# A change to a kernel

A Trainium2 kernel in raw Bass. Each change is traced through the code before it is run; then its result is given, and at the end why.

## The inputs

The reference program's inputs, by name, type and shape:

~~~text
x: float32 [16, 128, 256]
ctx_512: float32 [16, 128, 64]
L0_attn_Wk: float32 [256, 256]
L0_attn_bk: float32 [256]
L0_attn_Wv: float32 [256, 256]
L0_attn_bv: float32 [256]
L0_attn_Wr: float32 [256, 256]
L0_attn_br: float32 [256]
L0_attn_Wo: float32 [256, 256]
L0_attn_bo: float32 [256]
L0_attn_tmk: float32 [1, 1, 256]
L0_attn_tmv: float32 [1, 1, 256]
L0_attn_tmr: float32 [1, 1, 256]
L0_attn_time_decay: float32 [256]
L0_attn_time_first: float32 [256]
L0_ffn_rn_pre1: float32 [256]
L0_ffn_rn_pre2: float32 [256]
L0_ffn_rn_post1: float32 [256]
L0_ffn_rn_post2: float32 [256]
L0_ffn_rn_post: float32 [256]
L0_ffn_w_gate: float32 [256, 1024]
L0_ffn_w_up: float32 [256, 1024]
L0_ffn_w_down: float32 [1024, 256]
L0_ffn_router_w: float32 [256, 8]
L0_ffn_router_scale: float32 [256]
L0_ffn_per_expert_scale: float32 [8]
L0_ffn_we_gate: float32 [8, 256, 128]
L0_ffn_we_up: float32 [8, 256, 128]
L0_ffn_we_down: float32 [8, 128, 256]
L1_attn_Wq: float32 [2048, 256]
L1_attn_Wk: float32 [512, 256]
L1_attn_Wv: float32 [512, 256]
L1_attn_Wo: float32 [256, 2048]
L1_attn_qn_w: float32 [128]
L1_attn_kn_w: float32 [128]
L1_xattn_Wq: float32 [256, 256]
L1_xattn_Wkv_expand: float32 [512, 64]
L1_xattn_Wout: float32 [256, 256]
L1_ffn_w_gate: float32 [1024, 256]
L1_ffn_w_up: float32 [1024, 256]
L1_ffn_w_down: float32 [256, 1024]
~~~

## The kernel

This version passes the check below. Parts that the changes do not touch are left out, as marked.

~~~python
from contextlib import ExitStack
import numpy as np
import concourse.bass as bass
from concourse import mybir
ALU = mybir.AluOpType
ACT = mybir.ActivationFunctionType
AX = mybir.AxisListType
F32 = mybir.dt.float32
BF16 = mybir.dt.bfloat16
F32R = mybir.dt.float32r
I32 = mybir.dt.int32
P = 128
NB = 16
D = 256
KC = D // P
GB = 4
NG = NB // GB
# ... lines 18 to 46 left out
CONST = {}
_at = 0
for _name, _n in (("ident", P), ("cos", P), ("sin", P), ("window", P), ("causal", P),
# ... lines 50 to 75 left out
def rounds(engine, one):
    one(0, True, False)
    with engine.Fori(1, NG - 1) as g:
        one(g, False, False)
    one(NG - 1, False, True)
def load(nc, net):
    sp, dram = nc.sync, net.dram
    def load_x(g):
        sp.dma_start(net.x[:, GB * g:GB * g + GB, :],
                     dram["x"].rearrange("b t d -> t b d")[:, GB * g:GB * g + GB, :]).then_inc(net.in_x[g], 16)
# ... lines 86 to 91 left out
    for g in range(1, NG):
# ... lines 93 to 127 left out
def scale_of(pool, own, net, scratch, aggregated, ready, first, end, widen=1.0):
# ... lines 129 to 133 left out
    for first, end in ((0, head), (head, NB)):
        scale_of(pool, own, net, scratch, aggregated, ready, first, end)
def rwkv(nc, net, sem):
    with ExitStack() as ctx:
# ... lines 138 to 153 left out
        ps = ctx.enter_context(nc.psum_tensor("rw_psum", [P, 8, BANK], F32))
# ... lines 155 to 172 left out
        out_ready = sem("rw_out_ready")
        added = sem("rw_added")
# ... lines 175 to 179 left out
            load(nc, net)
            sp.wait_ge(net.keys_split, 4)
            sp.wait_ge(net.zeroed, 1)
            for t in range(2):
                set_keys(sp, net, t)
            sp.dma_start(net.later_keys[:].bitcast(F32), net.dram["ctx_keys"][:, 4:NB, :]).then_inc(net.keys_in[2], 16)
        def tokens(tile, back=0, c=None):
            rows = tile[:, 0:KC * GB * ROW].rearrange("p (g w) -> p g w", w=ROW)[:, :, 1 - back:ROW - back]
            return rows if c is None else rows[:, GB * c:GB * c + GB, :]
        def chunk(tile, c, at=0):
            return tile[:, CHUNK * c + at:CHUNK * c + at + CHUNK]
        def before(name, c=None):
            return tokens(state[name], 0, c)
        def pads(tile):
            return tile[:, 0:KC * GB * ROW].rearrange("p (g w) -> p g w", w=ROW)[:, :, 0:1]
        def by_row(tile, c=None):
            rows = tile[:].rearrange("p c (j t) -> p (c j) t", t=P)
            return rows if c is None else rows[:, GB * c:GB * c + GB, :]
        def by_pair(tile, i):
            return tile[:, :, 2 * P * i:2 * P * i + 2 * P]
        def out_bank(g):
            return 2 if g == NG - 1 else 0
        def col(base, c):
            return net.fvec[:, base + c:base + c + 1]
        @block.gpsimd
        def _(pool):
            own = Own(pool, own_pool)
            pool.memset(decay[:], 0.0).then_inc(preset, 1)
            for tile, value in ((h_high.bitcast(F32), 0.0), (h_low.bitcast(F32), 0.0), (k, FAR),
                                (e1, 0.0), (e2, 0.0), (e2v, 0.0)):
                pool.memset(pads(tile), value).then_inc(preset, 1)
            own.did(pool.memset(net.half[:], -0.5))
            own.wait(own.n)
            scale_of(pool, own, net, scratch, aggregated, rstd_ready, 0, GB)
            pool.memset(net.ones[:], 1.0).then_inc(preset, 1)
            for first, end in ((GB, 2 * GB), (2 * GB, NB)):
                scale_of(pool, own, net, scratch, aggregated, rstd_ready, first, end)
            pool.wait_ge(net.keys_in[0], 16)
            pool.wait_ge(net.in_const, 16)
            keys_own = Own(pool, net.own_keys)
            split_keys(pool, keys_own, net, 0)
            pool.wait_ge(net.keys_in[1], 16)
            for t in range(1, 4):
                split_keys(pool, keys_own, net, t)
            pool.wait_ge(normed, 1)
            scale_of(pool, own, net, scratch, first_aggregated, first_rstd, 0, GB, float(HD))
        @block.tensor
        def _(pe):
            def turn(g):
                pe.wait_ge(normed, g + 1)
                need(pe, added, GB * (g - 2))
                need(pe, lowered, KC * g)
                for c in range(KC):
                    for j in range(GB):
                        mm = pe.transpose(ps[:, c, j * P:j * P + P], h_tok[:, j, c * P:c * P + P], ident)
                mm.then_inc(turned, 1)
            def project(g, m):
                first = isinstance(g, int) and g == 0
                for oc in range(KC):
                    need(pe, taken, 3 * KC * (g - 1) + KC * m + oc + 1)
                    bank = ps[:, 2 + 2 * m + oc, :].rearrange("p (j t) -> p j t", t=P)
                    pe.wait_ge(padded, KC * (g + 1))
                    for step, (w, h) in enumerate(((w_high, h_high), (w_low, h_high), (w_high, h_low))):
                        if first:
                            pe.wait_ge((w_rounded, w_split, w_split)[step], 2 * KC * (m + 1))
                        if step == 2:
                            pe.wait_ge(lowered, KC * (g + 1))
                        for now in range(2):
                            for c in range(KC):
                                mm = pe.matmul(bank, w[:, m, now, c, oc * P:oc * P + P], tokens(h, 1 - now, c),
                                               start=(step == 0 and now == 0 and c == 0),
                                               stop=(step == 2 and now == 1 and c == KC - 1))
                    mm.then_inc(projected, 1)
            def bias(g):
                if g == NG - 1:
                    pe.wait_ge(taken, 3 * KC * g + KC)
                else:
                    pe.wait_ge(lowered, KC * min(g + 3, NG))
                    need(pe, added, GB * g)
                bo = net.rows[0:1, ROWS["L0_attn_bo"]].unsqueeze(1).broadcast_to([1, 2, D])
# ... lines 260 to 265 stand in the diff
                    for c in range(KC):
                        mm = pe.matmul(ps[:, out_bank(g) + j // 2, (j % 2) * D:(j % 2) * D + D],
                                       rw[:, c, j * P:j * P + P],
                                       net.rwkv_w[:, 3, c, :], start=False, stop=(j % 2 == 1 and c == KC - 1))
                    if j % 2 == 1:
                        mm.then_inc(out_ready, 1)
            ident = net.const[:, CONST["ident"]]
            pe.wait_ge(net.in_const, 16)
            pe.wait_ge(preset, 8)
            def one(g, first, last):
                if not last:
                    turn(g + 1)
                    project(g + 1, 0)
                if first:
                    pe.wait_ge(net.in_rwkv[3], 16)
                    pe.wait_ge(net.in_rows, 16)
                else:
                    bias(g - 1)
                    output(g - 1)
                if not last:
                    project(g + 1, 1)
                    project(g + 1, 2)
            turn(0)
            for m in range(3):
                project(0, m)
            for g in range(NG):
                one(g, g == 0, g == NG - 1)
            bias(NG - 1)
            output(NG - 1)
        @block.scalar
        def _(act):
            own = Own(act, own_act)
            def round_w(m):
                act.wait_ge(net.in_rwkv[m], 16)
                for now in range(2):
                    for c in range(KC):
                        factor = col(TMK + 2 * m, c) if now else keep[:, KC * m + c:KC * m + c + 1]
                        act.activation(w_high[:, m, now, c, :], net.rwkv_w[:, m, c, :], ACT.Copy,
                                       scale=factor).then_inc(w_rounded, 1)
            def normalise(g):
                need(act, turned, g)
                for j in range(GB):
                    b = GB * g + j
                    h = act.activation(h_tok[:, j, :], net.x[:, b, :], ACT.Identity,
                                       bias=shift[:, bass.ds(b, 1)], scale=net.rstd[:, bass.ds(b, 1)])
                h.then_inc(normed, 1)
            def pad_h(g):
                act.wait_ge(turned, g + 1)
                need(act, projected, 3 * KC * g)
                for c in range(KC):
                    act.activation(tokens(h_high, 0, c), ps[:, c, :].rearrange("p (j t) -> p j t", t=P),
                                   ACT.Copy).then_inc(padded, 1)
            def take(g, m):
                tile, func, bias, scale, read, times = (
                    (k, ACT.Identity, lambda c: col(BK, c), 1.0, z_ready, KC),
                    (v, ACT.Identity, lambda c: col(BV, c), 1.0, v_read, 1),
                    (er, ACT.Exp, lambda c: neg_br[:, c:c + 1], -1.0, er_read, 1))[m]
                need(act, read, times * g)
                for c in range(KC):
                    act.wait_ge(projected, 3 * KC * g + KC * m + c + 1)
# ... lines 326 to 331 stand in the diff
                    own.did(act.activation(tokens(e2, 0, c), by_row(z, c), ACT.Relu,
                                           bias=neg_decay[:, c:c + 1], scale=-1.0))
                for c in range(KC):
                    own.did(act.activation(tokens(e1, 0, c), by_row(z, c), ACT.Relu, bias=exp_decay[:, c:c + 1]))
                own.wait(own.n - KC)
                act.activation(tokens(e2), tokens(e2), ACT.Exp, scale=-1.0).then_inc(weight, 1)
                own.wait()
                act.activation(tokens(e1), tokens(e1), ACT.Exp, scale=-1.0).then_inc(weight, 1)
                act.wait_ge(capped, KC * (g + 1))
                act.activation(rho[:], rho[:], ACT.Exp).then_inc(weight, 1)
            act.wait_ge(net.in_fvec, 16)
            act.activation(exp_decay[:], net.fvec[:, DECAY:DECAY + KC], ACT.Exp).then_inc(decay_exp, 1)
            act.wait_ge(constants, 2)
            round_w(0)
            act.wait_ge(shift_ready, 1)
            normalise(0)
            act.wait_ge(preset, 8)
            pad_h(0)
            round_w(1)
            round_w(2)
            act.wait_ge(decay_exp, 2)
            take(0, 0)
            act.wait_ge(shift_ready, 2)
            normalise(1)
            take(0, 1)
            weigh(0)
            take(0, 2)
# ... lines 359 to 364 stand in the diff
                    normalise(g + 1)
                take(g, 1)
                weigh(g)
                take(g, 2)
# ... lines 369 to 374 stand in the diff
        @block.vector
        def _(dve):
            own = Own(dve, own_dve)
            def scan(g):
                for c in range(KC):
                    dve.wait_ge(taken, 3 * KC * g + c + 1)
                    own.did(dve.tensor_tensor_scan(chunk(state["pp"], c, 1), chunk(decay, c), chunk(k, c), FAR,
                                                   ALU.add, ALU.max))
                for c in range(KC):
                    own.wait(own.n - KC + 1 + c)
                    dve.tensor_tensor(by_row(z, c), tokens(k, 0, c), before("pp", c),
                                      ALU.subtract).then_inc(z_ready, 1)
                for c in range(KC):
                    dve.wait_ge(z_ready, KC * g + c + 1)
                    dve.tensor_scalar(rho[:, c, :], z[:, c, :], col(FIRST, c), CAP,
                                      ALU.add, ALU.min).then_inc(capped, 1)
            def lower(g):
                for c in range(KC):
                    dve.wait_ge(padded, KC * g + c + 1)
                    need(dve, projected, 3 * KC * g)
                    dve.tensor_tensor(tokens(h_low, 0, c), ps[:, c, :].rearrange("p (j t) -> p j t", t=P),
                                      tokens(h_high, 0, c).bitcast(F32), ALU.subtract).then_inc(lowered, 1)
            def divide(g):
                dve.wait_ge(er_read, g + 1)
                for i in range(2):
                    own.did(dve.reciprocal(by_pair(den, i), by_pair(den, i)))
                    own.wait()
                    need(dve, out_ready, 2 * g - 1 + i)
                    dve.tensor_tensor(by_pair(rw, i), by_pair(num, i), by_pair(den, i),
                                      ALU.mult).then_inc(rw_ready, 1)
            def accumulate(g):
                dve.wait_ge(weight, 3 * g + 1)
                dve.wait_ge(taken, 3 * KC * g + 2 * KC)
                dve.tensor_tensor(tokens(e2v), tokens(e2), tokens(v), ALU.mult).then_inc(e2v_ready, 1)
                dve.wait_ge(weight, 3 * g + 2)
                own.did(dve.tensor_tensor_scan(state["bb"][:, 1:], e1[:], e2[:], 0.0, ALU.mult, ALU.add))
                dve.wait_ge(e2v_ready, g + 1)
                own.did(dve.tensor_tensor_scan(state["aa"][:, 1:], e1[:], e2v[:], 0.0, ALU.mult, ALU.add))
                dve.wait_ge(weight, 3 * g + 3)
                own.wait(own.n - 1)
                own.did(dve.tensor_tensor(by_row(den), before("bb"), by_row(rho), ALU.add))
                own.wait(own.n - 1)
                dve.tensor_tensor(tokens(e2v), by_row(rho), tokens(v), ALU.mult).then_inc(v_read, 1)
                own.wait()
                dve.wait_ge(taken, 3 * KC * (g + 1))
                dve.scalar_tensor_tensor(by_row(den), tokens(er), 1.0, by_row(den), ALU.add,
                                         ALU.mult).then_inc(er_read, 1)
# ... lines 422 to 437 stand in the diff
                dve.wait_ge(shift_ready, 1)
                for b in range(GB):
                    dve.bn_aggr(net.mean_var[:, b, :], net.stats[:, b, :]).then_inc(first_aggregated, 1)
            def statistics(g):
                dve.wait_ge(net.in_x[g], 16)
                for b in range(GB * g, GB * g + GB):
                    own.did(dve.bn_stats(net.stats[:, b, :], net.x[:, b, :]))
                own.wait()
                for b in range(GB * g, GB * g + GB):
                    dve.bn_aggr(net.mean_var[:, b, :], net.stats[:, b, :]).then_inc(aggregated, 1)
            def find_shift(first, end):
                dve.wait_ge(aggregated, end)
                dve.scalar_tensor_tensor(shift[:, first:end], net.mean_var[:, first:end, 0], -1.0,
                                         net.rstd[:, first:end], ALU.mult, ALU.mult).then_inc(shift_ready, 1)
            def split_w(m):
                dve.wait_ge(net.in_rwkv[m], 16)
                for now in range(2):
                    for c in range(KC):
                        factor = col(TMK + 2 * m, c) if now else keep[:, KC * m + c:KC * m + c + 1]
                        dve.wait_ge(w_rounded, 2 * KC * m + KC * now + c + 1)
                        dve.scalar_tensor_tensor(w_low[:, m, now, c, :], net.rwkv_w[:, m, c, :], factor,
                                                 w_high[:, m, now, c, :].bitcast(F32), ALU.mult,
                                                 ALU.subtract).then_inc(w_split, 1)
            dve.wait_ge(net.in_fvec, 16)
            dve.tensor_scalar(neg_br[:], net.fvec[:, BR:BR + KC], -1.0, None, ALU.mult).then_inc(constants, 1)
            dve.tensor_scalar(keep[:], net.fvec[:, TMK:TMK + 3 * KC], -1.0, 1.0, ALU.mult,
                              ALU.add).then_inc(constants, 1)
            statistics(0)
            dve.wait_ge(decay_exp, 1)
            dve.tensor_scalar(neg_decay[:], exp_decay[:], -1.0, None, ALU.mult).then_inc(decay_exp, 1)
            dve.wait_ge(constants, 2)
            dve.wait_ge(rstd_ready, 1)
            find_shift(0, GB)
            split_w(0)
            dve.wait_ge(preset, 8)
            for c in range(KC):
                own.did(dve.tensor_scalar(tokens(decay, 0, c), tokens(decay, 0, c), exp_decay[:, c:c + 1], -1.0,
                                          ALU.add, ALU.mult))
            own.did(dve.memset(pads(decay), FAR))
            lower(0)
            split_w(1)
            statistics(1)
            split_w(2)
            dve.wait_ge(rstd_ready, 2)
            find_shift(GB, 2 * GB)
            dve.wait_ge(shift_ready, 2)
            own.wait()
            own.again()
            def one(g, first, last):
                scan(g)
                if first:
                    for later in range(2, NG):
                        statistics(later)
                    dve.wait_ge(rstd_ready, 3)
                    find_shift(2 * GB, NB)
                else:
                    divide(g - 1)
# ... lines 495 to 510 stand in the diff
    def unit(self, t, u):
        last = isinstance(t, int) and t == NB - 1
        return (self.units + 1) * t + u + 1 + (u + self.lag > self.at and not last)
    def head(self, t):
        if isinstance(t, int) and t == 0:
            return 0
        return (self.units + 1) * t - self.units + self.at - self.lag + 1
    def unit_bank(self, t, s, u):
        return self.unit(t if isinstance(t, int) else s + 2, u) % 2
    def head_bank(self, t, s):
        return self.head(t if isinstance(t, int) else s + 2) % 2
def pairs(engine, one, steps=NB):
    for s in range(2):
        one(s, s, s == 0, False)
    with engine.Fori(1, steps // 2 - 1) as p:
        for s in range(2):
            one(2 * p + s, s, False, False)
    for s in range(2):
        one(steps - 2 + s, s, False, s == 1)
def earlier(t, s, u, n, units):
    return (t, s, u - n) if u >= n else (t - 1, 1 - s, u - n + units)
def gqa(nc, net, sem):
    VW, HALVES, LEAD = 32, 2 * NB, 3
    FOLD = 4
    SLOTS, KEYS = 6, 4
    WIDEN = float(HD)
    PARTS = 4
    TR, O = 6, 7
    with ExitStack() as ctx:
        def sb(name, shape, dt=F32):
            return ctx.enter_context(nc.sbuf_tensor(name, shape, dt))
        h_tok = sb("gq_h_tok", [P, 2, D])
        h_parts = sb("gq_h_parts", [P, 2, KV_HEADS * 4, PARTS, HD], F32R)
        h_t = sb("gq_h_t", [P, SLOTS, BANK], F32R)
        kbd = net.kbd
        values = sb("gq_values", [P, 2, KV_HEADS, VW])
        least = sb("gq_least", [P, 2, 2, 4, 4])
        least_parts = sb("gq_least_parts", [P, 2, 4, P], F32R)
        least_t = sb("gq_least_t", [P, 2, BANK], F32R)
        chosen, minus = sb("gq_chosen", [P, 2]), sb("gq_minus", [P, 2, P], F32R)
        weights_t = sb("gq_weights_t", [P, 8, BANK])
        out_t = sb("gq_out_t", [P, 2, BANK])
        rsum, out = sb("gq_rsum", [P, 2, 4, 4]), sb("gq_out", [P, 2, 4, 4, HD])
        scratch, scratch2 = sb("gq_scratch", [P, NB]), sb("gq_scratch2", [P, NB])
        ps = ctx.enter_context(nc.psum_tensor("gq_psum", [P, 8, BANK], F32))
        aggregated = sem("gq_aggregated")
        rstd_ready = sem("gq_rstd")
        keys_in, keys_split, keys_set = net.keys_in, net.keys_split, net.keys_set
        h_split = sem("gq_h_split")
        tables_set = sem("gq_tables_set")
        ones_set, chosen_set = sem("gq_ones_set"), sem("gq_chosen_set")
        values_in = sem("gq_values_in")
        normed = sem("gq_normed")
        h_turned, h_taken = sem("gq_h_turned"), sem("gq_h_taken")
        scored = sem("gq_scored")
        topped = sem("gq_topped")
        least_high, least_split = sem("gq_least_high"), sem("gq_least_split")
        least_turned, least_taken = sem("gq_least_turned"), sem("gq_least_taken")
        shifted = sem("gq_shifted")
        weighed = sem("gq_weighed")
        attended = sem("gq_attended")
        out_taken = sem("gq_out_taken")
        out_turned = sem("gq_out_turned")
        inverted = sem("gq_inverted")
        out_read = sem("gq_out_read")
        added = sem("gq_added")
        own_pool = sem("gq_own_pool")
        aggregated_ffn, rstd_ffn = sem("gq_aggregated_ffn"), sem("gq_rstd_ffn")
        block = ctx.enter_context(nc.Block("gqa"))
        def out_bank(n):
            return {HALVES - 3: 0, HALVES - 2: 1}.get(n, O)
        def set_by(t):
            return 64 * (t // 2) + 64
        @block.sync
        def _(sp):
            for t in range(2, NB):
                sp.wait_ge(keys_split, t + 1)
                sp.wait_ge(keys_set[t % 2], set_by(t - 2))
                if t >= KEYS:
                    sp.wait_ge(shifted, 8 * (t - KEYS) + 8)
# ... lines 591 to 594 left out
        def _(pool):
# ... lines 596 to 614 left out
            def add(t):
                pool.wait_ge(out_read, 2 * t + 2)
                pool.tensor_tensor(net.x[:, t, :], net.x[:, t, :], out.rearrange("p c g j d -> p (c g j d)"),
                                   ALU.add).then_inc(added, 1)
# ... lines 619 to 648 left out
        def _(pe):
            ident = net.const[:, CONST["ident"]]
            def turn_head(n):
# ... lines 652 to 655 left out
                for j in range(4):
                    at = KV_HEADS * j + 4 * (n % 2)
                    mm = pe.transpose(ps[:, TR, j * P:j * P + P],
                                      h_parts[:, n // 2 % 2, at:at + 4].bitcast(F32), ident)
# ... lines 660 to 667 left out
            def turn_least(t):
                pe.wait_ge(least_split, t + 1)
                pe.wait_ge(h_taken, min(2 * t + 3, HALVES))
                for j in range(4):
                    mm = pe.transpose(ps[:, TR, j * P:j * P + P], least_parts[:, t % 2, j].bitcast(F32), ident)
# ... lines 673 to 685 left out
            def attend(n):
                pe.wait_ge(weighed, 4 * n + 4)
                pe.wait_ge(values_in, n // 2 + 1)
                if out_bank(n) == O:
# ... lines 690 to 692 left out
                for v in range(4):
                    mm = pe.matmul(ps[32 * v:32 * v + VW, out_bank(n), :], values[:, n // 2 % 2, 4 * (n % 2) + v, :],
                                   weights_t[:, 4 * (n % 2) + v], start=True, stop=True)
                mm.then_inc(attended, 1)
            def turn_out(n):
                pe.wait_ge(out_taken, n + 1)
                for j in range(4):
                    mm = pe.transpose(ps[:, out_bank(n), j * P:j * P + P], out_t[:, n % 2, j * P:j * P + P], ident)
# ... lines 701 to 724 left out
        def _(act):
            def take_head(n):
                act.wait_ge(h_turned, n + 1)
                need(act, shifted, 4 * (n - SLOTS) + 4)
                act.activation(h_t[:, n % SLOTS], ps[:, TR, :], ACT.Copy).then_inc(h_taken, 1)
            def take_least(t):
                act.wait_ge(least_turned, t + 1)
                need(act, shifted, 8 * (t - 2) + 8)
                act.activation(least_t[:, t % 2], ps[:, TR, :], ACT.Copy).then_inc(least_taken, 1)
# ... lines 734 to 738 left out
            def take_out(n):
                act.wait_ge(attended, n + 1)
                need(act, out_turned, n - 1)
                act.activation(out_t[:, n % 2], ps[:, out_bank(n), :], ACT.Copy).then_inc(out_taken, 1)
            zero = net.ones[:, 0:1].broadcast_to([P, 2 * BANK])
            act.activation(least_parts.rearrange("p s j t -> p (s j t)"), zero, ACT.Copy, scale=0.0).then_inc(tables_set, 1)
            act.wait_ge(chosen_set, 1)
            act.activation(minus[:], wide(chosen[:], [P, 2, P]), ACT.Copy, scale=-1.0).then_inc(tables_set, 1)
# ... lines 747 to 759 left out
        def _(dve):
# ... lines 761 to 782 left out
            def heads(n):
                return ps[:, out_bank(n), :].rearrange("p (j g v) -> p g j v", j=4, v=VW)
            def divide(n):
# ... lines 786 to 788 left out
                need(dve, added, n // 2)
                dve.tensor_tensor(out[:, n % 2], heads(n)[:, :, :, 0:HD], wide(rsum[:, n % 2], [P, 4, 4, HD]),
                                  ALU.mult).then_inc(out_read, 1)
            def measure(t):
                dve.wait_ge(added, t + 1)
                dve.bn_stats(net.stats[:, t, :], net.x[:, t, :])
            for t in range(3):
                normalise(t)
            dve.tensor_reduce(chosen[:], net.const[:, CONST["ident"]].rearrange("p (v c e) -> p c v e", v=4, e=2)[:, 0:2],
# ... lines 798 to 800 left out
            for n in range(-LEAD, HALVES + 1):
                if n >= 2:
                    divide(n - 2)
                for j in range(4):
# ... lines 805 to 810 left out
                    if j == 2 and n >= 5 and n % 2 and n // 2 < NB:
                        measure(n // 2 - 2)
# ... lines 813 to 821 left out
            measure(NB - 2)
            divide(HALVES - 1)
            measure(NB - 1)
# ... lines 825 to 842 left out
def experts(nc, net, sem, lasting):
# ... lines 844 to 846 left out
    with ExitStack() as ctx:
# ... lines 848 to 874 left out
        first = nc.alloc_sbuf_tensor_at("ex_first", [P, NB, D], F32, offset=places["egu"])
# ... lines 876 to 891 left out
        ps = ctx.enter_context(nc.psum_tensor("ex_psum", [P, 8, BANK], F32))
# ... lines 893 to 915 left out
        gathered = [lasting(f"ex_gathered{g}") for g in range(NG)]
# ... lines 917 to 942 left out
        def _(sp):
# ... lines 944 to 955 left out
            for g in range(NG):
                sp.wait_ge(gathered[g], 16 * TOP * GB)
            load_attn1(nc, net, ("wk", "wv", "wo"))
            sp.wait_ge(turned, NG)
# ... lines 960 to 1030 left out
        def _(pe):
            ident = net.const[:, CONST["ident"]]
            def turn(g):
# ... lines 1034 to 1043 left out
                for c in range(KC):
                    for j in range(GB):
                        mm = pe.transpose(ps[:, bank + c, j * P:j * P + P], y[:, GB * g + j, c * P:c * P + P], ident)
                mm.then_inc(turned, 1)
            def turn_ahead(g):
# ... lines 1049 to 1051 left out
                for c in range(KC):
                    for j in range(GB):
                        mm = pe.transpose(ps[:, ahead_bank(g) + c, j * P:j * P + P], y[:, GB * g + j, c * P:c * P + P],
                                          ident)
# ... lines 1056 to 1117 left out
            def slot_turn(k):
# ... lines 1119 to 1122 left out
                for c in range(KC):
                    for j in range(2):
                        mm = pe.transpose(ps[:, k % 2, (2 * c + j) * P:(2 * c + j + 1) * P],
                                          slot_rows[:, k % XINS, j, c * P:c * P + P], ident)
# ... lines 1127 to 1140 left out
            def slot_hidden(k):
# ... lines 1142 to 1145 left out
                for j in range(2):
                    mm = pe.transpose(ps[:, 6 + k % 2, j * P:j * P + P], s_hidden[:, k % 2, j, :], ident)
# ... lines 1148 to 1184 left out
            for g in range(NG):
# ... lines 1186 to 1195 left out
                if g + 1 < NG:
# ... lines 1197 to 1199 left out
        def _(act):
            def take(g):
                act.wait_ge(turned, g + 1)
                bank = turn_bank(g)
                if g == 0:
                    for c in range(KC):
                        act.activation(h_t[:, c, 0:GB * P], ps[:, bank + c, :], ACT.Copy).then_inc(pre_taken, 1)
                need(act, up_full, STEPS * g)
                for c in range(KC):
                    act.activation(h_high[:, c, :], ps[:, bank + c, :], ACT.Copy).then_inc(h_rounded, 1)
            def take_ahead(g):
                act.wait_ge(pre_turned, g)
                for c in range(KC):
                    act.activation(h_t[:, c, GB * P * g:GB * P * g + GB * P], ps[:, ahead_bank(g) + c, :],
                                   ACT.Copy).then_inc(pre_taken, 1)
            def round_weights(q):
                for hi, _, w in parts(q):
                    act.activation(hi, w, ACT.Copy).then_inc(w_rounded, 1)
# ... lines 1218 to 1222 left out
            def take_dense(g):
                act.wait_ge(down_done, STEPS * (g + 1))
                for i in range(2):
                    act.activation(dense[:, GB * g + 2 * i:GB * g + 2 * i + 2, :].rearrange("p j d -> p (j d)"),
                                   ps[:, 4 + i, :], ACT.Copy).then_inc(dense_taken, 1)
# ... lines 1228 to 1230 left out
            def weigh_first(g):
                act.wait_ge(gathered[g], 16 * TOP * GB)
                for b in range(GB * g, GB * g + GB):
                    act.activation(first[:, b, :], first[:, b, :], ACT.Copy,
# ... lines 1235 to 1252 left out
            def slot_round(k):
                act.wait_ge(s_turned, k + 1)
                need(act, s_full, k - 1)
                act.activation(s_high[:, k % 2].rearrange("p c t -> p (c t)"), ps[:, k % 2, :],
                               ACT.Copy).then_inc(s_rounded, 1)
# ... lines 1258 to 1262 left out
            def slot_hidden_round(k):
                act.wait_ge(t_turned, k + 1)
                need(act, s_done, k - 1)
                act.activation(t_high[:, k % 2, :], ps[:, 6 + k % 2, 0:2 * P], ACT.Copy).then_inc(t_rounded, 1)
            def slot_take(k):
                act.wait_ge(s_done, k + 1)
                need(act, stored[k % OUTS], 16 * (k // OUTS))
                act.activation(s_out[:, k % OUTS].rearrange("p j d -> p (j d)"), ps[:, 4 + k % 2, :],
                               ACT.Copy).then_inc(s_taken, 1)
# ... lines 1272 to 1283 left out
            for g in range(1, NG):
# ... lines 1285 to 1288 left out
            for g in range(NG):
# ... lines 1290 to 1292 left out
                for q in range(STEPS):
# ... lines 1294 to 1299 left out
                    act.activation(high[:, q % 2, :], gated[:, q % 2, :], ACT.Copy).then_inc(high_ready, 1)
                    if g == 0 and q + 4 < STEPS:
                        round_weights(q + 4)
                    if g == 1 and q < 4:
                        for n in range(3 * q, 3 * q + 3):
                            hi, _, w = expert_chunk(n)
                            act.activation(hi, w, ACT.Copy).then_inc(e_rounded, 1)
# ... lines 1307 to 1310 left out
                if g + 1 < NG:
                    take(g + 1)
                    take_dense(g)
            act.wait_ge(down_done, STEPS * NG)
# ... lines 1315 to 1319 left out
        def _(dve):
# ... lines 1321 to 1323 left out
            def read_logits():
                dve.wait_ge(routed, NG)
# ... lines 1326 to 1474 left out
            def measure(first_b, end):
                for b in range(first_b, end):
                    own.did(dve.bn_stats(net.stats[:, b, :], net.x[:, b, :]))
            def late(n):
# ... lines 1479 to 1495 left out
                if n == 14:
                    add_dense(8, 12)
                    dve.wait_ge(x_added, 1)
                    measure(0, 4)
                if n == 15:
                    scale_mixture(3)
            def last():
                dve.wait_ge(x_added, 2)
                measure(4, 8)
                scale_sum(8, 12, 3)
                add_sum(8, 12)
                measure(8, 12)
# ... lines 1508 to 1512 left out
                for i, first_b in enumerate((NB - 4, NB - 2)):
                    scale_sum(first_b, first_b + 2, 4 + i)
                    add_sum(first_b, first_b + 2)
                    measure(first_b, first_b + 2)
# ... lines 1517 to 1555 left out
            for g in range(NG):
# ... lines 1557 to 1596 left out
def windowed(nc, net, sem):
# ... lines 1598 to 1612 left out
    with ExitStack() as ctx:
# ... lines 1614 to 1633 left out
        ps = ctx.enter_context(nc.psum_tensor("wi_psum", [P, 8, BANK], F32))
# ... lines 1635 to 1661 left out
        added = sem("wi_added")
# ... lines 1663 to 1744 left out
        def _(pe):
            ident = net.const[:, CONST["ident"]]
            def turn_h(t, s):
                pe.wait_ge(normed, t + 1)
                need(pe, turned_p_taken, U * (t - 1))
                for c in range(KC):
                    mm = pe.transpose(ps[:, bank_of("h"), c * P:c * P + P], h_tok[:, s, c * P:c * P + P], ident)
                mm.then_inc(turned, 1)
            def turn_heads(what, t, g):
# ... lines 1754 to 1765 left out
                for j in range(4):
                    mm = pe.transpose(ps[:, bank_of(what, g), j * P:j * P + P], straight[:, slot(what, g), j, :], ident)
                mm.then_inc(turned, 1)
            def turn_weights(t, g):
# ... lines 1770 to 1777 left out
                for j in range(4):
                    mm = pe.transpose(ps[:, bank_of("p", g), j * P:j * P + P], weights[:, g % 2, j, :], ident)
# ... lines 1780 to 1818 left out
            def project_out(t, g):
                pe.wait_ge(attended_taken, U * t + g + 1)
                pe.wait_ge(out_low_ready, U * t + g + 1)
                if g == 0:
                    need(pe, added, t)
# ... lines 1824 to 1869 left out
        def _(act):
            def take(what, t, s, g):
                act.wait_ge(projected, of_six(what, t, g) + 1)
                bank = ps[:, PJ + of_six(what, 0, g) % 2, :]
                if what == "v":
                    need(act, attended, U * (t - 1))
                    act.activation(values[:, s], bank, ACT.Copy).then_inc(proj_taken, 1)
# ... lines 1877 to 1883 left out
                act.activation(raw[:, at].rearrange("p j d -> p (j d)"), bank, ACT.Copy).then_inc(proj_taken, 1)
# ... lines 1885 to 1887 left out
            def take_high(name):
                act.activation(piece(w_high, name), piece(raw_w, name), ACT.Copy).then_inc(w_rounded, 1)
            def take_turned(what, t, s, g=0):
                act.wait_ge(turned, number(what, t, g) + 1)
                bank = ps[:, bank_of(what, g), :]
                if what == "h":
                    need(act, projected, of_six("q", t - 2, 3) + 1)
                    act.activation(h_high[:, s].rearrange("p c t -> p (c t)"), bank[:, 0:D],
                                   ACT.Copy).then_inc(turned_taken, 1)
# ... lines 1897 to 1899 left out
                act.activation(tile.rearrange("p j t -> p (j t)"), bank, ACT.Copy).then_inc(turned_taken, 1)
# ... lines 1901 to 1909 left out
            def take_attended(t, g):
                act.wait_ge(attended, U * t + g + 1)
                need(act, output, U * t + g - 1)
                act.activation(out_high[:, g % 2].rearrange("p j t -> p (j t)"), ps[:, AV, :],
                               ACT.Copy).then_inc(attended_taken, 1)
# ... lines 1915 to 1943 left out
        def _(dve):
# ... lines 1945 to 2016 left out
            def finish(t):
                dve.wait_ge(output, U * (t + 1))
                dve.tensor_tensor(net.x[:, t, :], net.x[:, t, :], ps[:, OUT, 0:D], ALU.add).then_inc(added, 1)
                dve.wait_ge(added, t + 1)
# ... lines 2021 to 2072 left out
            dve.tensor_copy(ident_b[:], net.const[:, CONST["ident"]]).then_inc(tables_ready, 1)
# ... lines 2074 to 2084 left out
def cross(nc, net, sem):
# ... lines 2086 to 2097 left out
    with ExitStack() as ctx:
# ... lines 2099 to 2110 left out
        ps = ctx.enter_context(nc.psum_tensor("cr_psum", [P, 8, BANK], F32))
# ... lines 2112 to 2128 left out
        out_ready = sem("cr_out_ready")
# ... lines 2130 to 2132 left out
        added = sem("cr_added")
# ... lines 2134 to 2169 left out
        def _(pe):
            ident = net.const[:, CONST["ident"]]
            def turn_h(t, s):
# ... lines 2173 to 2175 left out
                for c in range(KC):
                    mm = pe.transpose(ps[:, bank_of("h"), c * P:c * P + P], h_tok[:, s, c * P:c * P + P], ident)
                mm.then_inc(turned, 1)
            def project_qk(t, s):
                pe.wait_ge(context_in[s], (t - s) * 8 + 16)
                need(pe, added, t - 2)
# ... lines 2182 to 2208 left out
            def turn_weights(t, s, u):
# ... lines 2210 to 2213 left out
                elif u == 1:
                    need(pe, out_ready, KC * t)
                else:
                    pe.wait_ge(taken, number("p", t, u - 2) + 1)
                for j in range(4):
                    mm = pe.transpose(ps[:, bank_of("p", u), j * P:j * P + P], weights[:, s, u, j * P:j * P + P], ident)
# ... lines 2220 to 2230 left out
            def turn_out(t):
                pe.wait_ge(out_taken, t + 1)
                pe.wait_ge(taken, number("p", t, 3) + 1)
                for u in range(U):
                    mm = pe.transpose(ps[:, bank_of("o"), u * P:u * P + P], out_t[:, u * P:u * P + P], ident)
                mm.then_inc(out_turned, 1)
            def turn_out_f(t):
                pe.wait_ge(out_ready, KC * (t + 1))
                pe.wait_ge(proj_taken, 2 * (t + 3) if not (isinstance(t, int) and t >= NB - 2) else 2 * NB)
                if isinstance(t, int) and t >= NB - 2:
                    pe.wait_ge(added, t)
                for c in range(KC):
                    mm = pe.transpose(ps[:, PJ, c * P:c * P + P], out.rearrange("p c u j d -> p c (u j d)")[:, c, :], ident)
# ... lines 2244 to 2291 left out
        def _(act):
            def take_h(t):
                act.wait_ge(turned, number("h", t) + 1)
                need(act, projected, 2 * t - 1)
                act.activation(h_t.rearrange("p c t -> p (c t)"), ps[:, bank_of("h"), 0:D],
                               ACT.Copy).then_inc(taken, 1)
            def take_projected(t, s, n):
                act.wait_ge(projected, 2 * t + n + 1)
                if n == 0:
                    need(act, scored, U * (t - 1))
                    need(act, spread, KC * (t - 1))
                    act.activation(qk[:, s].rearrange("p m c t -> p (m c t)"), ps[:, PJ, :],
                                   ACT.Copy).then_inc(proj_taken, 1)
                else:
                    need(act, attended, U * (t - 1))
                    act.activation(values[:, s, :, 0:XHD], ps[:, PJ, 0:D].rearrange("p (h d) -> p h d", d=XHD),
                                   ACT.Copy).then_inc(proj_taken, 1)
# ... lines 2309 to 2311 left out
            def take_weights(t, s, u):
                act.wait_ge(turned, number("p", t, u) + 1)
                need(act, attended, U * (t - 1) + u + 1)
                act.activation(weights_t[:, u], ps[:, bank_of("p", u), :], ACT.Copy).then_inc(taken, 1)
            def take_out(t):
                act.wait_ge(attended, U * (t + 1))
                need(act, out_turned, t)
                act.activation(out_t[:], ps[:, AV, :], ACT.Copy).then_inc(out_taken, 1)
            def take_out_f(t):
                act.wait_ge(out_f_turned, t + 1)
                act.activation(out_f.rearrange("p c t -> p (c t)"), ps[:, PJ, 0:D],
                               ACT.Copy).then_inc(out_f_taken, 1)
# ... lines 2324 to 2352 left out
        def _(dve):
# ... lines 2354 to 2369 left out
            def divide(t):
# ... lines 2371 to 2376 left out
                for c in range(KC):
                    dve.tensor_tensor(out[:, c], by_unit[:, c, :, :, 0:XHD], wide(shares[:, c], [P, U, 2, XHD]),
                                      ALU.mult).then_inc(out_ready, 1)
            def finish(t):
                dve.wait_ge(result, t + 1)
                dve.tensor_tensor(net.x[:, t, :], net.x[:, t, :], ps[:, PJ, 0:D], ALU.add).then_inc(added, 1)
                dve.wait_ge(added, t + 1)
# ... lines 2384 to 2397 left out
            dve.tensor_copy(ident_b[:], net.const[:, CONST["ident"]]).then_inc(tables_ready, 1)
# ... lines 2399 to 2405 left out
def silu_ffn(nc, net, sem):
    with ExitStack() as ctx:
# ... lines 2408 to 2414 left out
        ps = ctx.enter_context(nc.psum_tensor("ff_psum", [P, 8, BANK], F32))
# ... lines 2416 to 2427 left out
        added = sem("ff_added")
# ... lines 2429 to 2431 left out
        def _(sp):
            with sp.Fori(0, NG) as g:
                sp.wait_ge(added, GB * (g + 1))
                sp.dma_start(net.dram["out"].rearrange("(g j) t d -> g t j d", j=GB)[g],
                             net.x.rearrange("p (g j) d -> p g j d", j=GB)[:, g]).then_inc(stored, 16)
            sp.wait_ge(stored, 16 * NG)
# ... lines 2438 to 2442 left out
        def _(pe):
            ident = net.const[:, CONST["ident"]]
            def turn(g):
                pe.wait_ge(normed, g + 1)
                need(pe, h_split, 2 * KC * g)
                for c in range(KC):
                    for j in range(GB):
                        mm = pe.transpose(ps[:, TURN + c, j * P:j * P + P], h_tok[:, j, c * P:c * P + P], ident)
# ... lines 2451 to 2464 left out
            def down(g, q):
                pe.wait_ge(high_ready, HC * g + q + 1)
                if q == 0:
                    need(pe, added, GB * g)
# ... lines 2469 to 2490 left out
        def _(act):
            def take(g):
                act.wait_ge(turned, g + 1)
                need(act, up_full, HC * g)
                for c in range(KC):
                    act.activation(h_high[:, c, :], ps[:, TURN + c, :], ACT.Copy).then_inc(h_split, 1)
            def one(g, first, last):
                for q in range(HC):
# ... lines 2499 to 2503 left out
                    act.activation(high[:, q % 2, :], gated[:, q % 2, :], ACT.Copy).then_inc(high_ready, 1)
# ... lines 2505 to 2509 left out
        def _(dve):
# ... lines 2511 to 2517 left out
            def finish(g):
                dve.wait_ge(down_done, HC * (g + 1))
                for j in range(GB):
                    b = GB * g + j
                    dve.tensor_tensor(net.x[:, b, :], net.x[:, b, :],
                                      ps[:, DOWN + j // 2, (j % 2) * D:(j % 2) * D + D], ALU.add).then_inc(added, 1)
# ... lines 2524 to 2547 left out
            finish(NG - 1)
def decoder(nc, dram):
    with ExitStack() as ctx:
# ... lines 2551 to 2557 left out
        net = Net()
        net.dram, net.places, net.spent = dram, {}, []
        net.fvec, net.rows, net.const = sb("fvec", [P, KC * len(FVEC)]), sb("rows", [P, ROWS_N]), sb("const", [P, CONST_N])
        net.x, net.ctx = sb("x", [P, NB, D]), sb("ctx", [P, NB, CTX])
        net.stats = sb("stats", [P, NB, 6])
        net.mean_var, net.rstd = sb("mean_var", [P, NB, 2]), sb("rstd", [P, NB])
        net.ones, net.half = sb("ones", [P, P]), sb("minus_half", [P, NB * EXPERTS])
        net.router_w = sb("router_w", [P, KC, EXPERTS])
        net.wq, net.wk = placed("wq", [P, KC, HEADS * DH]), placed("wk", [P, KC, KVH * DH])
        net.wv, net.wo = placed("wv", [P, KC, KVH * DH]), placed("wo", [P, HEADS, D])
        net.in_fvec, net.in_const, net.in_rows = sem("in_fvec"), sem("in_const"), sem("in_rows")
        net.in_rwkv, net.in_ctx = [sem(f"in_rwkv{m}") for m in range(4)], sem("in_ctx")
        net.in_ffn0, net.in_attn1, net.in_late = sem("in_ffn0"), sem("in_attn1"), sem("in_late")
        net.in_x = [sem(f"in_x{g}") for g in range(NG)]
        net.ffn_rows = nc.dram_tensor("ffn_rows", (NB * P, D), F32, kind="Internal").ap()
        net.slot_y = nc.dram_tensor("slot_y", (TILES * P, D), F32, kind="Internal").ap()
# ... lines 2574 to 2610 left out
        net.xwq, net.xwout = sb("xwq", [P, KC, D]), sb("xwout", [P, KC, D])
        net.xwkv, net.own_last = sb("xwkv", [CTX, 2 * D]), sem("own_last")
        net.gate1, net.up1 = placed("gate1", [P, KC, HIDDEN]), placed("up1", [P, KC, HIDDEN])
        net.down1 = placed("down1", [P, HC, D])
        windowed(nc, net, sem)
        third_stage.close()
        net.gate1_high, net.up1_high = sb("gate1_high", [P, KC, HIDDEN], F32R), sb("up1_high", [P, KC, HIDDEN], F32R)
        net.down1_high = sb("down1_high", [P, HC, D], F32R)
        net.gate1_low, net.up1_low, net.down1_low = (
            in_place(nc, f"{n}_low", net.places[n], w.shape)
            for n, w in (("gate1", net.gate1), ("up1", net.up1), ("down1", net.down1)))
        cross(nc, net, sem)
        silu_ffn(nc, net, sem)
def constants():
    const = np.zeros((P, CONST_N), np.float32)
    p = np.arange(P)
    const[:, CONST["ident"]] = np.eye(P)
# ... lines 2628 to 2678 left out
~~~

## The check

Each version is built for the chip and then run in the instruction-level simulator with its race detector on. The run must end, and the outputs must be finite and agree with the reference within bounds. A version can fail by a data race, a semaphore race, a deadlock, NaN or inf, wrong values, a read of memory that it has not written, or a refusal by the build. The simulator fills memory that was never written with NaN and refuses most reads of bytes that still belong to an earlier tile.

## Change 1, to the kernel above

~~~diff
--- before.py
+++ after.py
@@ -260,6 +260,11 @@
                 for i in range(2):
                     pe.matmul(ps[:, out_bank(g) + i, :].rearrange("p (j d) -> p j d", d=D), net.ones[0:1, 0:P], bo,
                               start=True, stop=False)
+                pe.wait_ge(net.in_x[g], 16)
+                for i in range(2):
+                    b = GB * g + 2 * i
+                    pe.matmul(ps[:, out_bank(g) + i, :], ident, net.x[:, b:b + 2, :].rearrange("p b d -> p (b d)"),
+                              start=False, stop=False)
             def output(g):
                 for j in range(GB):
                     pe.wait_ge(rw_ready, 2 * g + j // 2 + 1)
@@ -326,6 +331,12 @@
                     act.activation(tokens(tile, 0, c),
                                    ps[:, 2 + 2 * m + c, :].rearrange("p (j t) -> p j t", t=P),
                                    func, bias=bias(c), scale=scale).then_inc(taken, 1)
+            def keep_sum(g):
+                for i in range(2):
+                    b = GB * g + 2 * i
+                    act.wait_ge(out_ready, 2 * g + i + 1)
+                    act.activation(net.x[:, b:b + 2, :].rearrange("p b d -> p (b d)"), ps[:, out_bank(g) + i, :],
+                                   ACT.Copy).then_inc(added, 2)
             def weigh(g):
                 for c in range(KC):
                     act.wait_ge(z_ready, KC * g + c + 1)
@@ -359,6 +370,8 @@
             own.again()
             def one(g):
                 pad_h(g)
+                if g >= 2:
+                    keep_sum(g - 2)
                 take(g, 0)
                 if g + 1 < NG:
                     act.wait_ge(shift_ready, 3)
@@ -369,6 +382,8 @@
                 own.again()
             for g in range(1, NG):
                 one(g)
+            for g in (NG - 2, NG - 1):
+                keep_sum(g)
             act.wait_ge(projected, 3 * KC * NG)
             zero = net.ones[:, 0:1].broadcast_to([P, 4 * KV_HEADS * P])
             act.activation(net.kbd_all[:], zero, ACT.Copy, scale=0.0).then_inc(net.zeroed, 1)
@@ -422,16 +437,10 @@
                 dve.wait_ge(v_read, g + 1)
                 own.did(dve.tensor_tensor(by_row(num), before("aa"), tokens(e2v), ALU.add))
                 own.wait()
-            def add(g):
+            def measure(g):
                 for i in range(2):
-                    dve.wait_ge(out_ready, 2 * g + i + 1)
+                    dve.wait_ge(added, GB * g + 2 * i + 2)
                     for j in (2 * i, 2 * i + 1):
-                        b = GB * g + j
-                        dve.tensor_tensor(net.x[:, b, :], net.x[:, b, :],
-                                          ps[:, out_bank(g) + i, (j % 2) * D:(j % 2) * D + D],
-                                          ALU.add).then_inc(added, 1)
-                    for j in (2 * i, 2 * i + 1):
-                        dve.wait_ge(added, GB * g + j + 1)
                         own.did(dve.bn_stats(net.stats[:, GB * g + j, :], net.x[:, GB * g + j, :]))
             def measure_first():
                 own.wait()
@@ -495,16 +504,16 @@
                 if not last:
                     lower(g + 1)
                 accumulate(g)
-                if not first and not last:
-                    add(g - 1)
-                    if g == 1:
+                if g >= 2:
+                    measure(g - 2)
+                    if g == 2:
                         measure_first()
                 own.again()
             for g in range(NG):
                 one(g, g == 0, g == NG - 1)
             divide(NG - 1)
-            add(NG - 2)
-            add(NG - 1)
+            measure(NG - 2)
+            measure(NG - 1)
 class Ring:
     def __init__(self, units, lag, at):
         self.units, self.lag, self.at = units, lag, at
~~~

### Trace

1. Hunks in order.
 - PE `bias(g)`: adds a wait on `net.in_x[g]` and two fp32 identity matmuls of `net.x` into banks `out_bank(g)`, `out_bank(g)+1`.
 - ACT: new `keep_sum(g)` waits `out_ready`, copies those banks into `net.x` and increments `added` by 2.
 - ACT `one(g)`: calls `keep_sum(g - 2)` after `pad_h(g)` when g >= 2.
 - ACT tail: `keep_sum(2)`, `keep_sum(3)`.
 - DVE: `add` becomes `measure`, which waits `added` and runs `bn_stats`; the tensor_tensor adds and their increments go.
 - DVE `one`: `measure(g - 2)` for g >= 2, `measure_first` at g == 2; tail `measure(2)`, `measure(3)`.

2. Operands of the new matmul. `ident` is `net.const[:, CONST["ident"]]`, [128,128] fp32. The right side is `net.x[:, b:b + 2, :]`, adjacent rows merged to [128,512]. The output is one bank of 512 fp32, within the limit the Trainium skill gives in its PSUM page. `ident` is assigned in the PE function before `bias` is first called, and that call comes after `pe.wait_ge(net.in_const, 16)`. The product is x itself, since the identity is symmetric. Legal.

3. Accumulation bits. The bias matmul of the same bank has `start=True` and covers all 512 columns (2 x D). The x matmul then has `start=False` and adds; the output matmuls add to halves of the bank; the stop comes at j odd, c == KC-1. The two banks i=0 and i=1 open separately, so neither `start` clears the other's bits. The sum is bias + x + output, which is what the old code produced in two steps.

4. Does PE read x before it is loaded, or after it is overwritten? `load_x` increments `net.in_x[g]` by 16 and the wait is 16. The PE loop is `for g in range(NG)`, so the index is an int. The overwrite is in `keep_sum(g)`, behind `out_ready >= 2g+i+1`, put on the last matmul of bank i. Matmuls complete in program order, by the TensorE page of the Trainium skill, so the x read of that bank is over.

5. Other readers of old x. DVE `statistics(2)` and `(3)` run in `one(0)`, and `find_shift(2 * GB, NB)` there waits `aggregated`, which follows them. `divide(0)` in `one(1)` comes later, gives `rw_ready`, then `out_ready`. ACT `normalise(g)` increments `normed` on its last instruction, which PE `turn(g)` awaits before `output(g)`. Both readers are ordered before the write.

6. The count of `added`. Each `keep_sum(g)` adds 2 twice, total 4 = GB, so after g it reads 4(g+1), the same per round as before. `measure(g)` waits 4g+2 for rows 0,1 and 4g+4 for rows 2,3. For g=0: 2, 4; for g=3: 14, 16. One engine makes all increments, in order, so no wait can be met by a different row's increment. An increment of 2 by a compute instruction is unusual: the overview of the Trainium skill lists compute semaphores as stepping by 1, and the printed code has no other compute step of 2. No builder check against it is printed; this remains a small risk of refusal.

7. Bank conflicts. ACT reads bank `out_bank+0` after `out_ready` 2g+1 while PE writes `out_bank+1`: different banks. Next writer of banks 0,1 after `output(g)`: in PE `one(g+2)`, `turn(g+3)` has `need(pe, added, GB * (g+1))`, which is `keep_sum(g)` complete. `bias(g+1)` asks the same count. `bias(3)` goes to banks 2,3 after `taken` 3*KC*3+KC, the last take(3,0) read; it does not touch banks 0,1, which `keep_sum(2)` may still be reading. Closed.

8. Is there a cycle, since ACT now serves `added`? First trips: PE `one(0)` does turn(1), project(1,0..2); ACT `one(1)` does pad_h(1), take(1,0), normalise(2), the rest, with no `keep_sum`. PE `one(1)`: turn(2) needs `added` 0, project(2,0) needs `padded` 6 from ACT pad_h(2), which needs `turned` 3 and `projected` 12, both earlier on PE. Then `bias(0)` needs `lowered` 6: lower(2) in DVE `one(1)`, after divide(0). `output(0)` needs `rw_ready` 2 from divide(0). ACT `keep_sum(0)` sits after pad_h(2), so all its feeders precede it.

9. Middle trip. PE `one(2)`: turn(3) needs `normed` 4, from ACT `one(2)` after `keep_sum(0)` and take(2,0); take(2,0) needs project(2,0), already on PE before output(0). turn(3) also needs `added` 4, from `keep_sum(0)`. Then ACT `one(3)` pad_h(3) unlocks project(3,0); `bias(1)` needs `added` 4 and `lowered` 8; `keep_sum(1)` follows. DVE lower(3) and divide(1) are in DVE `one(2)`, before accumulate(2) and `measure(0)`, which wants `added` 4, met. No ring.

10. Last trip. PE `one(3)`: `bias(2)` needs `added` 8, from `keep_sum(1)`. `output(2)` needs divide(2), after scan(3), which waits take(3,0); on ACT that is just behind `keep_sum(1)`. DVE `measure(1)` wants 8, met. divide(3) needs `out_ready` 5 and 6 from output(2); then bias(3), output(3). ACT finishes `one(3)`, then `keep_sum(2)`, `keep_sum(3)`. DVE `measure(2)`, `measure(3)` want up to 16. All end. The later `kbd_all` zeroing is only delayed; SP waits on `net.zeroed`, and nothing printed in the chain to `output(3)` waits on that.

11. `stats` and `mean_var`. `measure(0)` at g == 2 fills rows 0-3, then `measure_first` does `own.wait()` and bn_aggr. The earlier aggregates are behind `aggregated` waits, and the pool's read of `mean_var` is behind `rstd_ready`. Pool awaits `first_aggregated`, only later now. The body of `Own` is left out; `measure` registers four `bn_stats` like `add` did, in trips 2 and 3 instead of 1 and 2, and the other `own.wait` uses are relative to `own.n`. `keep_sum` does not touch ACT's `own`, so `own.n - KC` in `weigh` is unchanged.

12. Values. x passes through an fp32 matmul with identity and fp32 accumulation, so the difference from the old sum is at rounding level. The ACT copy from PSUM is fp32 to fp32 in SBUF, 512 elements in one bank, legal.

13. Weighing. No printed line gives a conflict, a cycle or a wrong sum. The riskiest new access is ACT overwriting `net.x` that PE, ACT and DVE read before; `act.wait_ge(out_ready, 2 * g + i + 1)` closes it, with `need(pe, added, ...)` closing bank reuse. Left over are the increment by 2 and the unseen `Own`. The forecast is a pass.

Verdict before the run: it passes the check (chance of passing: 84 in 100).

### Result

The version passed the check. It also gave the right result on a Trainium2 chip.

## Why change 1 passed

A near version deadlocked:

~~~text
DeadlockException: Deadlock detected!
simulate(): machine quiescent with 31 timeline(s) still parked — deadlock:
  core 0 I-130: parked on SemWait { wait: SyncWait { sync_type: semaphore, id: 149, ant_name: Some("rw_first_aggregated"), wait_mode: sem_ge_imm, wait_value: Some(4), wait_reg: None }, receive_overhead_ns: 35 }
  core 0 I-362: parked on SemWait { wait: SyncWait { sync_type: semaphore, id: 133, ant_name: Some("rw_padded"), wait_mode: sem_ge_imm, wait_value: Some(6), wait_reg: None }, receive_overhead_ns: 29 }
  core 0 I-724: parked on SemWait { wait: SyncWait { sync_type: semaphore, id: 144, ant_name: Some("rw_out_ready"), wait_mode: sem_ge_imm, wait_v
~~~

From that version to this one:

~~~diff
--- before.py
+++ after.py
@@ -371,4 +371,6 @@
             def one(g):
                 pad_h(g)
+                if g >= 2:
+                    keep_sum(g - 2)
                 take(g, 0)
                 if g + 1 < NG:
@@ -378,9 +380,9 @@
                 weigh(g)
                 take(g, 2)
-                keep_sum(g - 1)
                 own.again()
             for g in range(1, NG):
                 one(g)
-            keep_sum(NG - 1)
+            for g in (NG - 2, NG - 1):
+                keep_sum(g)
             act.wait_ge(projected, 3 * KC * NG)
             zero = net.ones[:, 0:1].broadcast_to([P, 4 * KV_HEADS * P])
@@ -503,7 +505,7 @@
                     lower(g + 1)
                 accumulate(g)
-                if not first and not last:
-                    measure(g - 1)
-                    if g == 1:
+                if g >= 2:
+                    measure(g - 2)
+                    if g == 2:
                         measure_first()
                 own.again()
~~~

The change could most easily break by deadlock, since ACT now raises `added`, which PE waits on.

PE `one(1)` issues `project(2, 0)` before `bias(0)` and `output(0)`. That call contains `pe.wait_ge(padded, KC * (g + 1))`, which is 6 for g = 2. `pad_h(2)` supplies the last two of those increments. `keep_sum(0)` waits for `out_ready`, which only `output(0)` raises. ACT must therefore issue `pad_h(2)` before `keep_sum(0)`. The passing lines do so: `pad_h(g)`, then `if g >= 2: keep_sum(g - 2)`.

The near version ended `one(g)` with `keep_sum(g - 1)`, so `keep_sum(0)` closed ACT trip 1, ahead of `pad_h(2)`. The message fits: `I-362` is parked on `rw_padded` at 6, and `I-724` on `rw_out_ready`, its value cut off. That these are `project(2, 0)` and `keep_sum(0)` is likely, as the message prints only semaphores. `I-130`, on `rw_first_aggregated` at 4, is Pool waiting downstream, since `measure_first` was never reached.

The deciding rule comes from the code: on one in-order queue, a wait may not precede the instruction its own fulfilment needs. The chip run of this version was right; no chip run of the near version is shown.

The trace in hindsight. The forecast was right, and step 8 decided it: "`keep_sum(0)` sits after pad_h(2), so all its feeders precede it". That is exactly the order the near version reversed. Steps 9 and 10 carry it through the later trips, and their counts hold on recount: `added` 4 and `lowered` 8 for `bias(1)`, `added` 8 for `bias(2)`, `out_ready` 5 and 6 for `divide(3)`.



Step 11 rested partly on the left-out body of `Own`, and said so. The result settles that doubt for this version, and also step 6's "small risk of refusal": an increment of 2 by a compute instruction was accepted by the build and ran correctly on the chip.

To carry over. When work moves to another engine's in-order queue in a software-pipelined loop, place its wait only after every instruction on that queue that the producer needs before it can signal. Here that meant delaying `keep_sum` by two trips, behind `pad_h(g)`.
